# A change to a kernel

A Trainium2 kernel in raw Bass. Each change is traced through the code before it is run; then its result is given, and at the end why.

## The inputs

From the reference program:

~~~python
kernel_name = 'mk_adj_preln_d1_adj_r2_b8da49'
_drawn_inputs = setup_inputs
def setup_inputs(seed: int=0):
    np.random.seed(seed)
    _w = jnp.asarray
    def _rec_inputs():
        import jax
        import jax.numpy as jnp
        _gk = jax.random.key(seed)
        x = 7.22e-05 + 1 * jax.random.normal(jax.random.fold_in(_gk, 1), (32, 256, 1024), jnp.float32)
        _w = (1.0 + jnp.arange(256, dtype=jnp.float32)) ** (-0.5)
        _w = _w / _w.mean()
        _pij = jnp.clip(0.0078125 * _w[:, None] * _w[None, :], 0.0, 1.0)
        _a = jax.random.uniform(jax.random.fold_in(_gk, 2), (256, 256)) < _pij
        _a = jnp.logical_or(_a, jnp.swapaxes(_a, -1, -2))
        _a = jnp.logical_or(_a, jnp.eye(256, dtype=bool))
        _af = _a.astype(jnp.float32)
        _af = _af * jax.random.uniform(jax.random.fold_in(_gk, 3), (256, 256), jnp.float32, 0.05, 0.0885215)
        adj = _af
        return (x, adj)
    x, adj = _rec_inputs()
    def _L0_gnn_setup():
        import jax, jax.numpy as jnp
        import numpy as np
        B, S, N = (8, 256, 1024)
        HID = 256
        K = 8
        def _construct_adj(x, k):
            Bn, Sn, Nn = x.shape
            fv = x.mean(axis=1)
            nf = fv / jnp.linalg.norm(fv, axis=1, keepdims=True)
            sim = nf[:, :, None] * nf[:, None, :]
            kk = min(k, Nn - 1)
            _, idx = jax.lax.top_k(sim, kk + 1)
            idx = idx[..., 1:]
            b_ix = jnp.arange(Bn)[:, None, None]
            r_ix = jnp.arange(Nn)[None, :, None]
            adj = jnp.zeros((Bn, Nn, Nn), x.dtype).at[b_ix, r_ix, idx].set(1.0)
            adj = jnp.maximum(adj, jnp.swapaxes(adj, 1, 2))
            d = jnp.arange(Nn)
            adj = adj.at[:, d, d].set(1.0)
            return adj
        def _gc(x, adj, W, b):
            deg = adj.sum(axis=2, keepdims=True)
            deg = jnp.where(deg == 0, jnp.ones_like(deg), deg)
            h = x @ W.T + b
            return jnp.einsum('bij,bjh->bih', adj / deg, h)
        key = jax.random.key(seed)
        k0, k1, k2 = jax.random.split(key, 3)
        x = jax.random.normal(k0, (B, S, N), jnp.float32)
        W1 = jax.random.normal(k1, (HID, S), jnp.float32) * 0.02
        b1 = jnp.zeros((HID,), jnp.float32)
        W2 = jax.random.normal(k2, (S, HID), jnp.float32) * 0.02
        b2 = jnp.zeros((S,), jnp.float32)
        return {'x': x, 'W1': W1, 'b1': b1, 'W2': W2, 'b2': b2}
    _L0_gnn_all = _L0_gnn_setup()
    _L0_gnn_in = {k: v for k, v in _L0_gnn_all.items() if k in ('b1', 'b2')}
    del _L0_gnn_all
    return {'x': x, 'adj': adj, 'L0_gnn_b1': _L0_gnn_in['b1'], 'L0_gnn_b2': _L0_gnn_in['b2']}
def setup_inputs(seed=0):
    import zlib
    import numpy as np
    out = dict(_drawn_inputs(seed))
    spreads = {'L0_gnn_b1': (0.0, 0.555), 'L0_gnn_b2': (0.0, 0.1)}
    factors = {}
    for name, (base, spread) in spreads.items():
        noise = np.random.default_rng([zlib.crc32(name.encode()), seed]).standard_normal(out[name].shape)
        drawn = base * np.exp(spread * noise) if base else spread * noise
        out[name] = jnp.asarray(drawn.astype(out[name].dtype))
    for name, factor in factors.items():
        out[name] = (out[name] * factor).astype(out[name].dtype)
    return out
~~~

## The kernel

This version passes the check below. Parts that the changes do not touch are left out, as marked.

~~~python
import concourse.bass as bass
from concourse import mybir
from concourse.alu_op_type import AluOpType as ALU
from contextlib import ExitStack
ACT = mybir.ActivationFunctionType
AX = mybir.AxisListType
F32 = mybir.dt.float32
F16 = mybir.dt.float16
BF16 = mybir.dt.bfloat16
U32 = mybir.dt.uint32
B, S, N = 32, 256, 1024
P = 128
KC = S // P
HALF = 512
NH = N // HALF
TOPK = 8
NC = 8
NU = TOPK
U0 = 1
# ... lines 20 to 24 left out
LANES = 32
PARTS = 3
GB = P // LANES
SIZES = (4,) * 8
NG = len(SIZES)
# ... lines 30 to 39 stand in the diff
TINY = 2.0 ** -40
ROOM = 2.0 ** 14
SHRINK = 16.0
CLASS_WANT = (1, -2, 0, -3)
UMARK = 16.0
def node_class_constants():
    import numpy as np
    lanes = np.arange(P)
    cls, part, b = lanes % NC, (lanes % LANES) // NC, lanes // LANES
    live = part < PARTS
    want = np.where(live, np.array(CLASS_WANT)[cls % 4] + UMARK * (cls // 4), 99).astype(np.float32)
    neg1 = np.where(live & (part >= 1), -1, 0)
# ... lines 52 to 71 left out
C_WANT, C_NEG1, C_NEG2, C_PLAIN, C_SHUT, C_PICK = 0, 1, 2, 3, 4, 5
C_BASE = C_PICK + 64
C_ISU = C_BASE + 96
C_ALL = C_ISU + GB
def gnn_kernel(nc, x, adj_t, bias1, bias1_row, bias2_row, consts, out):
    x_v = x.rearrange("b (k p) n -> b p k n", p=P)
    out_v = out.rearrange("b (k p) n -> b p k n", p=P)
    with ExitStack() as ctx:
        def sb(name, shape, dt=F32):
            return ctx.enter_context(nc.sbuf_tensor(name, shape, dt))
        def sem(name):
            return ctx.enter_context(nc.semaphore(name))
# ... lines 84 to 89 stand in the diff
        cs = sb("cs", [P, C_ALL])
        b1 = sb("b1", [P, KC])
        b1r = sb("b1r", [P, S])
        b2r = sb("b2r", [P, S])
        ones = sb("ones", [P, P], F32)
        ones_h = sb("ones_h", [P, P], F16)
# ... lines 96 to 101 left out
        fv = sb("fv", [P, N + PAD])
        kind = sb("kind", [P, N], F16)
        onehot = sb("onehot", [P, 2, N], BF16)
        wa = onehot[:, 1].bitcast(F32).rearrange("p (k s) -> p k s", k=KC)
        top = sb("top", [P, 2, 8])
        idx = sb("idx", [P, 8], U32)
# ... lines 108 to 114 stand in the diff
        std = sb("std", [P, RB, KC])
        nw = sb("nw", [P, 6, KC])
        r0 = sb("r0", [P, RB, KC])
        rstd = sb("rstd", [P, RB, KC])
        nbias = sb("nbias", [P, RB, KC])
        s_all = sb("s_all", [P, RG, GB, KC])
        gat = sb("gat", [P, GB, NU, 2, KC], F16)
        hu = sb("hu", [P, GB, KC, NU])
# ... lines 123 to 128 left out
        q1u = sb("q1u", [P, KC, GB, NU])
        q1r = sb("q1r", [P, 2, KC, GB, LANES], F16)
# ... lines 131 to 134 left out
        acc = sb("acc", [P, 2, NH, KC, GB])
        ka = sb("ka", [P, 2, KC, GB])
        yu = sb("yu", [P, KC, GB, NU])
        ys = sb("ys", [P, KC, GB, NU])
        us = sb("us", [P, 7, KC, GB])
# ... lines 140 to 149 stand in the diff
        pm_n = pm[:, 0:96]
        pm_q = pm[:, 128:256].rearrange("p (m c) -> p m c", m=KC)
        pm_r = pm[:, 256:512]
        ps_w = ps[:, 0, 0:S]
# ... lines 154 to 156 left out
        x_in = [[sem(f"x_in{s}{k}") for k in range(KC)] for s in range(NX)]
        x_first = [[sem(f"x_first{k}{half}") for half in range(NH)] for k in range(KC)]
        stored = [sem(f"stored{s}") for s in range(NX)]
# ... lines 160 to 170 left out
        act_sums = sem("act_sums")
# ... lines 172 to 179 left out
        lo_ready = sem("lo_ready")
# ... lines 181 to 184 left out
        onehot_ready = sem("onehot_ready")
# ... lines 186 to 199 left out
        row_x = sem("row_x")
        row_a = sem("row_a")
        row_t = sem("row_t")
        row_b = sem("row_b")
        row_w = sem("row_w")
# ... lines 205 to 208 left out
        yu_put = sem("yu_put")
        late_step = sem("late_step")
        q2_ready = sem("q2_ready")
        l1_ps = sem("l1_ps")
        hi2_ready = sem("hi2_ready")
        lo2_ready = sem("lo2_ready")
        l2_ps = sem("l2_ps")
        done = sem("done")
        done_last = sem("done_last")
        def batches(g):
            return range(FIRST[g], FIRST[g] + SIZES[g])
        def is_group(g):
            return 0 <= g < NG
        def is_batch(n):
            return 0 <= n < B
        def ends(g):
            if g < 0:
                return 0
            return FIRST[g] + SIZES[g] if g < NG else B
        def front(g, q):
            if g + 1 >= NG:
                return None
# ... lines 231 to 271 stand in the diff
            dve.wait_ge(s, value)
            dve.memset(spare[:, column:column + 1], 0.0)
        block = ctx.enter_context(nc.Block())
        @block.sync
        def _(sp):
            def load(n):
                if n == 0:
                    for k in range(KC):
                        for half in range(NH):
                            cols = slice(half * HALF, (half + 1) * HALF)
                            sp.dma_start(xs[:, 0, k, cols], x_v[0, :, k, cols]).then_inc(x_first[k][half], 16)
                    return
                for k in range(KC):
                    sp.dma_start(xs[:, n % NX, k], x_v[n, :, k]).then_inc(x_in[n % NX][k], 16)
            for n in range(FIRST[1] + 1):
                load(n)
            for dst, src in ((wt[:], adj_t.rearrange("(k p) o -> p k o", p=P)), (cs[:], consts),
                             (b1[:], bias1), (b1r[:], bias1_row.to_broadcast([P, S])),
                             (b2r[:], bias2_row.to_broadcast([P, S]))):
                sp.dma_start(dst, src).then_inc(loaded, 16)
            for n in range(FIRST[1] + 1, NX):
                load(n)
            for n in range(B):
                if n == B - 1:
                    for i in range(NH * KC):
                        cols = slice(i // KC * HALF, (i // KC + 1) * HALF)
                        sp.wait_ge(done_last, i + 1)
# ... lines 299 to 305 stand in the diff
                    if m + NX < B:
                        sp.wait_ge(stored[m % NX], 16 * (m // NX + 1))
                        load(m + NX)
            for n in range(B - NX, B):
                last = NH * KC - 1 if n == B - 1 else 0
                sp.wait_ge(stored[n % NX], 16 * (n // NX + 1 + last))
        @block.tensor
        def _(pe):
            pe.wait_ge(const_ready, 5)
            def weight_sums():
                pe.wait_ge(wabs, 1)
                for k in range(KC):
                    last = pe.matmul(ps_w, ones[:], wa[:, k], start=(k == 0), stop=(k == KC - 1))
                last.then_inc(wsum, 1)
            def first_means(n):
                o = slice(LANE[n] * LANES, (LANE[n] + 1) * LANES)
                for k in range(KC):
                    for part, s in ((0, hi_ready), (1, lo_ready)):
                        pe.wait_ge(s, KC * n + k + 1)
                        for half in range(NH):
                            last = pe.matmul(means_bank(0, half)[o, :], ones_h[:, 0:LANES],
                                             hl[:, n % NHL, part, k, half * HALF:(half + 1) * HALF],
# ... lines 328 to 372 stand in the diff
                    pe.wait_ge(fv_copied, NH * g + 1)
                for k in range(KC):
                    for part in range(2):
                        for n in batches(g):
                            o = slice(LANE[n] * LANES, (LANE[n] + 1) * LANES)
                            last = pe.matmul(means_bank(g, half)[o, :], ones_h[:, 0:LANES], hl[:, n % NHL, part, k, cols],
                                             start=(k == 0 and part == 0), stop=(k == KC - 1 and part == 1))
                last.then_inc(fv_ready, 1)
            def class_sizes(g):
                pe.wait_ge(cr_ready, 2 * (g + 1))
                pe.wait_ge(row_x, 2 * g + 1)
                pe.matmul(pm_n, ones_h[:], cr[:], start=True, stop=True).then_inc(n_ready, 1)
            def pair_product(q):
                for k in range(KC):
                    for part, w in ((0, wh), (0, wl), (1, wh)):
                        last = pe.matmul(pm_r, q[:, part, k].rearrange("p b c -> p (b c)"), w[:, k],
                                         start=(k == 0 and part == 0 and w is wh), stop=(k == KC - 1 and part == 1))
                last.then_inc(row_ps, 1)
            def plain_rows(g):
                pe.wait_ge(q1r_ready, 2 * (g + 1))
                if g > 0:
                    pe.wait_ge(row_x, 2 * g)
                    pe.wait_ge(fv_copied, NH * (g + 1))
                else:
                    pe.wait_ge(fv_copied, NH)
                    pe.wait_ge(w_ready, 1)
                pair_product(q1r)
            def times_q1(g):
                pe.wait_ge(q1_ready, 4 * (g + 1))
                pe.wait_ge(nd_ready, g + 1)
                pe.wait_ge(row_x, 2 * g + 1)
                for m in range(KC):
                    for k in range(KC):
                        last = pe.matmul(pm_q[:, m], wt[:, k, m * P:(m + 1) * P], q1[:, k],
                                         start=(k == 0), stop=(k == KC - 1))
                last.then_inc(wq1_ready, 1)
            def times_q2(g):
                pe.wait_ge(q2_ready, 2 * KC * (g + 1))
                pe.wait_ge(v1_ready, KC * (g + 1))
                if is_group(g + 1):
                    pe.wait_ge(fv_copied, NH * (g + 2) if g > 0 else NH + 1)
# ... lines 414 to 420 left out
            for u in units(0, 0)[:EARLY - 1]:
                main(*u)
            plain_rows(0)
            for u in units(0, 0)[EARLY - 1:EARLY]:
                main(*u)
            class_sizes(0)
            for g in range(NG):
                us = units(g, 0) + units(g, 1)
                for i in range(0, len(us), 2):
                    for u in us[i:i + 2]:
                        if g > 0 or us.index(u) >= EARLY:
                            main(*u)
                        if g == 1 and i == 0 and u == us[0]:
# ... lines 434 to 440 stand in the diff
                        means(g + 1, i // 2 - 1)
                us = units(g, 2) + units(g, 3)
                main(*us[0])
# ... lines 444 to 446 left out
                main(*us[1])
                times_q2(g)
                main(*us[2])
                rows(*us[:2])
                main(*us[3])
                rows(*us[2:4])
# ... lines 453 to 472 left out
        def _(act):
            act.wait_ge(const_ready, 5)
            act.activation(spare[:, 6:7], eps[:], ACT.Sqrt)
            def prepare():
                act.wait_ge(scale_ready, 1)
                act.activation(wh[:], wt[:], ACT.Copy, scale=scal(S_)).then_inc(w_hi, 1)
            def root(n):
                if not is_batch(n):
                    return
                if on_scalar(n):
                    act.wait_ge(act_vars, KC * scalar_count(n))
                else:
                    act.wait_ge(mv_done, KC * by_vector(n))
                act.activation(std[:, n % RB], mv[:, n % RB, :, 1], ACT.Sqrt, bias=eps[:]
# ... lines 487 to 506 stand in the diff
                    act.activation(mv[:, n % RB, k, 1:2], sums[:, 1, k:k + 1], ACT.Copy, scale=1.0 / N
                                   ).then_inc(act_vars, 1)
            def h_chunk(n, k):
                c = KC * n + k
                if k == 0:
                    act.wait_ge(coef_ready, n + 1)
                if c >= NHF:
                    act.wait_ge(lo_ready, c - NHF + 1)
                act.activation(hf[:, c % NHF], xs[:, n % NX, k], ACT.Relu, bias=nbias[:, n % RB, k:k + 1],
                               scale=rstd[:, n % RB, k:k + 1],
                               accum_out=s_all[:, GROUP[n] % RG, LANE[n], k:k + 1]).then_inc(h_ready, 1)
            def h_hi(n, k):
# ... lines 519 to 537 stand in the diff
                if g > 1:
                    act.wait_ge(q2_ready, 2 * KC * (g - 1))
                for m in range(KC):
                    act.activation(v1[:, g % 2, m], pm_q[:, m], ACT.Relu, bias=b1[:, m:m + 1]
# ... lines 542 to 551 stand in the diff
            def class_count(g):
                act.wait_ge(onehot_ready, g + 1)
                act.activation(kind[:], onehot[:, g % 2], ACT.Copy, accum_out=count[:]).then_inc(count_ready, 1)
            def make_h(n, k):
# ... lines 556 to 558 left out
            root(0)
            h_chunk(0, 0)
            root(1)
            h_hi(0, 0)
            make_h(0, 1)
            root(2)
# ... lines 565 to 567 left out
            root(3)
# ... lines 569 to 571 left out
            root(4)
            make_h(3, 1)
            means_copy(0, 0)
            means_copy(0, 1)
            root(5)
            make_h(4, 0)
            make_h(4, 1)
            make_h(5, 0)
            prepare()
            make_h(5, 1)
            root(6)
            split_rows(0)
            y_hi(*unit(0, 0)[1:])
            y_hi(*unit(0, 1)[1:])
            make_h(6, 0)
            root(7)
            y_hi(*unit(0, 2)[1:])
            y_hi(*unit(0, 3)[1:])
            class_values(0)
            make_h(6, 1)
            y_hi(*unit(0, 4)[1:])
            y_hi(*unit(0, 5)[1:])
            make_h(7, 0)
            root(8)
            make_h(7, 1)
            y_hi(*unit(0, 6)[1:])
            y_hi(*unit(0, 7)[1:])
            means_copy(1, 0)
            means_copy(1, 1)
# ... lines 601 to 610 stand in the diff
            class_count(1)
            round_rest(2)
            make_h(9, 1)
            make_h(10, 0)
            for g in range(1, NG):
                us = units(g, 0) + units(g, 1)
                to = is_group(g + 1)
                if g == 1:
                    y_hi(*us[0][1:])
                    y_hi(*us[1][1:])
                    make_h(10, 1)
                    y_hi(*us[2][1:])
# ... lines 623 to 638 left out
                else:
# ... lines 640 to 651 left out
                    y_hi(*us[4][1:])
                    y_hi(*us[5][1:])
# ... lines 654 to 657 left out
                    y_hi(*us[6][1:])
                    y_hi(*us[7][1:])
                    make_h(n, 1)
                split_rows(2 * g + 1)
                if g == 1:
                    n = front(g, 2)
# ... lines 664 to 670 stand in the diff
                if to:
                    class_count(g + 1)
                    split_rows(2 * (g + 1))
                make_h(n, 1)
# ... lines 675 to 679 left out
        def _(pool):
# ... lines 681 to 686 left out
            def coefs(n):
# ... lines 688 to 694 left out
                pool.tensor_tensor(nw[:, 0], r, r, ALU.mult).then_inc(newton, 1)
                pool.tensor_scalar(nw[:, 1], var, EPS, 1.0, ALU.add, ALU.mult).then_inc(newton, 1)
                pool.tensor_scalar(nw[:, 4], mean, -1.0, 0.0, ALU.mult, ALU.add).then_inc(newton, 1)
                pool.wait_ge(newton, base + 2)
                pool.tensor_tensor(nw[:, 2], nw[:, 0], nw[:, 1], ALU.mult).then_inc(newton, 1)
                pool.wait_ge(newton, base + 4)
                pool.tensor_scalar(nw[:, 3], nw[:, 2], -0.5, 1.5, ALU.mult, ALU.add).then_inc(newton, 1)
                pool.wait_ge(newton, base + 5)
                pool.tensor_tensor(rstd[:, s], nw[:, 3], r, ALU.mult).then_inc(newton, 1)
                pool.wait_ge(newton, base + 6)
                pool.tensor_tensor(nbias[:, s], nw[:, 4], rstd[:, s], ALU.mult).then_inc(coef_ready, 1)
            def gather(n):
                g, j, slot = GROUP[n], LANE[n], n % NHL
# ... lines 708 to 712 left out
                with ExitStack() as regs:
                    at = [regs.enter_context(pool.register(f"at{n}_{t}")) for t in range(TOPK)]
# ... lines 715 to 719 left out
                pool.tensor_tensor(hu[:, j], hl[:, slot, 0, :, U0:U0 + NU], hl[:, slot, 1, :, U0:U0 + NU],
                                   ALU.add).then_inc(hu_ready, 1)
            def plain_q1(g):
# ... lines 723 to 725 left out
                src = s_t[:].rearrange("p b k -> p k b").unsqueeze(3).to_broadcast([P, KC, GB, PARTS])
                hi, lo = [q1r[:, part, :, :, 0:PARTS * NC].rearrange("p k b (j c) -> p k b j c", c=NC)[:, :, :, :, 0]
                          for part in range(2)]
                pool.tensor_copy(hi, src).then_inc(q1r_ready, 1)
                pool.wait_ge(q1r_ready, 2 * g + 1)
                pool.tensor_tensor(lo, src, hi, ALU.subtract).then_inc(q1r_ready, 1)
            def class_q1(g):
# ... lines 733 to 741 left out
                for src, cols in ((s_t[:], slice(0, NC, 4)), (s_u[:], slice(2, NC, 4)),
                                  (s_all[:, g % RG], slice(1, NC, 2))):
                    n = NC // cols.step
                    pool.tensor_tensor(q[:, :, :, cols],
                                       src.rearrange(kb).unsqueeze(3).to_broadcast([P, KC, GB, n]),
                                       rdeg[:, s, :, cols].unsqueeze(1).to_broadcast([P, KC, GB, n]),
                                       ALU.mult).then_inc(q1_ready, 1)
# ... lines 749 to 752 left out
                pool.tensor_scalar(rdeg9[:, s], rdeg[:, s], DEG, 1.0, ALU.mult, ALU.mult).then_inc(q1_step, 1)
                pool.tensor_scalar(kr[:], rdeg[:, s], DEG / SHRINK, scal(S_9), ALU.mult, ALU.mult).then_inc(q1_step, 1)
# ... lines 755 to 759 left out
            def class_sums(g):
                s = g % 2
                step = [STEPS * g]
                def add(o, a, b, op=ALU.add):
# ... lines 764 to 782 left out
                pool.tensor_tensor(pt[:, 4], nv[:, :, :, 3], pt[:, 1], ALU.add).then_inc(p2_ready, 1)
                pool.tensor_tensor(pt[:, 5], nv[:, :, :, 1], vk[:, :, :, 3], ALU.add).then_inc(p2_ready, 1)
                pool.wait_ge(p2_ready, 4 * g + 2)
                pool.tensor_tensor(o[:, :, :, 6], pt[:, 4], pt[:, 2], ALU.add).then_inc(p2_ready, 1)
                pool.tensor_tensor(o[:, :, :, 3], pt[:, 5], pt[:, 3], ALU.add).then_inc(p2_ready, 1)
            USTEPS = 7
            def u_nodes(g):
# ... lines 790 to 793 left out
                for m in range(KC):
                    pool.tensor_tensor(yu[:, m], v1[:, s, m, 32:64].rearrange("p (b u) -> p b u", b=GB), mask,
                                       ALU.mult).then_inc(u_step, 1)
                pool.wait_ge(u_step, base + 2)
                pool.tensor_tensor(ys[:], yu[:], rdeg9[:, s, :, 4:5].unsqueeze(1).to_broadcast(full), ALU.mult
                                   ).then_inc(u_step, 1)
                pool.tensor_tensor(us[:, 0:4].rearrange("p t k b -> p k b t"), yu[:, :, :, 0:4], yu[:, :, :, 4:8],
                                   ALU.add).then_inc(u_step, 1)
                pool.wait_ge(u_step, base + 4)
                pool.tensor_scalar(ys[:], ys[:], scal(S_9), 1.0, ALU.mult, ALU.mult).then_inc(u_step, 1)
                pool.tensor_tensor(us[:, 4:6], us[:, 0:2], us[:, 2:4], ALU.add).then_inc(u_step, 1)
# ... lines 805 to 811 stand in the diff
                pool.tensor_tensor(yhl[:, :, 1].rearrange("p b k u -> p k b u"), ys[:], hi_v, ALU.subtract
                                   ).then_inc(yhl_ready, 1)
            def put_u(n):
# ... lines 815 to 822 stand in the diff
                pool.wait_ge(p2_ready, 4 * (g + 1))
                pool.wait_ge(u_step, USTEPS * (g + 1))
                pool.wait_ge(hi2_ready, NH * ends(g))
                if g > 0:
                    pool.wait_ge(row_ps, 2 * g)
                pool.tensor_tensor(ka[:, 0], acc[:, s, 0], acc[:, s, 1], ALU.add).then_inc(late_step, 1)
                pool.tensor_tensor(o[:, :, :, 2:NC:4], o[:, :, :, 2:NC:4],
                                   us[:, 6].unsqueeze(3).to_broadcast([P, KC, GB, 2]), ALU.add
                                   ).then_inc(late_step, 1)
                pool.wait_ge(late_step, base + 1)
                pool.tensor_scalar(ka[:, 1], ka[:, 0], scal(S_9I), 1.0, ALU.mult, ALU.mult).then_inc(late_step, 1)
                pool.wait_ge(late_step, base + 3)
                pool.tensor_tensor(ka[:, 0], ka[:, 1], us[:, 6], ALU.add).then_inc(late_step, 1)
# ... lines 836 to 848 left out
                for k in range(KC):
                    pool.wait_ge(q2_ready, 2 * KC * g + k + 1)
                    pool.tensor_tensor(dst[1][k], wide[k], dst[0][k], ALU.subtract).then_inc(q2_ready, 1)
# ... lines 852 to 874 left out
            for g in range(1, NG):
                first = FIRST[g]
# ... lines 877 to 901 left out
        def _(dve):
            def stats(n, k, halves=(0, 1)):
                if n is None or not is_batch(n):
                    return
                if n > 0:
                    dve.wait_ge(x_in[n % NX][k], 16 * (n // NX + (1 if n % NX else 0)))
                for half in halves:
                    if n == 0:
                        dve.wait_ge(x_first[k][half], 16)
                    dve.bn_stats(bn[:, n % 2, k, half], xs[:, n % NX, k, half * HALF:(half + 1) * HALF]
                                 ).then_inc(stats_done, 1)
            def mean_var(n):
                if n is None or not is_batch(n):
                    return
                hold(dve, stats_done, NH * KC * by_vector(n), 0)
                for k in range(KC):
                    dve.bn_aggr(mv[:, n % RB, k], bn[:, n % 2, k].rearrange("p a c -> p (a c)")
                                ).then_inc(mv_done, 1)
            def root_inverse(n):
                if n is None or not is_batch(n):
# ... lines 922 to 924 left out
            def h_lo(n, k):
                if n is None:
                    return
                c = KC * n + k
# ... lines 929 to 942 stand in the diff
                dve.wait_ge(l2_ps, turn(2, n, half))
                i = place(2, n, half)
                if n == B - 1:
                    for m in range(KC):
                        dve.scalar_tensor_tensor(xs[:, n % NX, m, cols], bank(i, m),
                                                 scal(S_C2), xs[:, n % NX, m, cols], ALU.mult, ALU.add
                                                 ).then_inc(done_last, 1)
                    return
                for piece in pieces(i):
                    ms = slice(*piece)
                    last = dve.scalar_tensor_tensor(xs[:, n % NX, ms, cols], banks(i, piece), scal(S_C2),
                                                    xs[:, n % NX, ms, cols], ALU.mult, ALU.add)
                last.then_inc(done, 1)
            def top_a(g):
                base = TK * g
                dve.wait_ge(fv_copied, NH * (g + 1))
                dve.memset(fv[:, N:N + PAD], -1.0).then_inc(topk, 1)
                hold(dve, topk, base + 1, 1)
                dve.max(top[:, 0], fv[:]).then_inc(topk, 1)
                dve.tensor_scalar(kind[:], fv[:, 0:N], 0.0, None, ALU.is_gt).then_inc(topk, 1)
# ... lines 963 to 976 left out
            def kinds(g):
                base = TK * g
                dve.wait_ge(topk, base + 7)
                dve.scalar_tensor_tensor(kind[:], fv[:, 0:N], 0.0, kind[:], ALU.min, ALU.add).then_inc(topk, 1)
# ... lines 981 to 983 left out
            def classes(g):
                dve.wait_ge(topk, TK * (g + 1))
                if g > 1:
                    dve.wait_ge(l2_ps, NH * ends(g - 2))
                if g == 0:
                    dve.tensor_scalar(onehot[:, 0], kind[:], cs[:, C_WANT:C_WANT + 1], None, ALU.is_equal,
                                      ALU.add, accum_out=count[:]).then_inc(onehot_ready, 1)
                else:
                    dve.tensor_scalar(onehot[:, g % 2], kind[:], cs[:, C_WANT:C_WANT + 1], None, ALU.is_equal
                                      ).then_inc(onehot_ready, 1)
            def class_counts(g):
                if g == 0:
                    dve.wait_ge(onehot_ready, 1)
# ... lines 997 to 1005 left out
            def class_degrees(g):
                dve.wait_ge(n_ready, g + 1)
                dve.tensor_tensor(nd[:, g % 2], pm_n, cs[:, C_BASE:C_BASE + 96], ALU.add).then_inc(nd_ready, 1)
# ... lines 1009 to 1012 left out
            def top_sums(g):
                dve.wait_ge(gathered, TOPK * ends(g))
                dve.tensor_reduce(s_t[:], gat[:].rearrange("p b u a k -> p b k (u a)"), AX.X, ALU.add
                                  ).then_inc(sums_ready, 1)
            def u_sums(g):
                dve.wait_ge(hu_ready, ends(g))
                dve.tensor_reduce(s_u[:], hu[:], AX.X, ALU.add).then_inc(sums_ready, 1)
            def rows_x(r):
# ... lines 1021 to 1039 stand in the diff
                instruction.then_inc(scale_step, 1)
                step[0] += 1
            def settle():
                dve.wait_ge(scale_step, step[0])
            def weights_abs():
                dve.wait_ge(loaded, 16 * 5)
                dve.scalar_tensor_tensor(wa, wt[:], -1.0, wt[:], ALU.mult, ALU.max).then_inc(wabs, 1)
            def scale_bounds():
                then(dve.tensor_reduce(bound[:, 0:1], b1r[:], AX.X, ALU.max))
                then(dve.tensor_reduce(bound[:, 1:2], b1r[:], AX.X, ALU.min))
# ... lines 1050 to 1052 left out
            def scale_powers():
# ... lines 1054 to 1065 left out
                dve.tensor_scalar(scal(S_), inverse, ROOM / 2, None, ALU.mult).then_inc(scale_ready, 1)
                then(dve.tensor_scalar(scal(S_I), power, 1 / ROOM, None, ALU.mult))
            def scale_rows():
# ... lines 1069 to 1080 left out
                dve.tensor_scalar(b2r[:], b2r[:], scal(S_81), None, ALU.mult).then_inc(scale_ready, 1)
            def weights_lo():
                dve.wait_ge(w_hi, 1)
                dve.scalar_tensor_tensor(wl[:], wt[:], scal(S_), wh[:], ALU.mult, ALU.subtract).then_inc(w_ready, 1)
# ... lines 1085 to 1111 left out
            h_lo(3, 0)
            root_inverse(4)
            h_lo(3, 1)
            stats(5, 0)
            stats(5, 1)
            mean_var(5)
            top_a(0)
            root_inverse(5)
            top_b(0)
            top_c(0)
            top_d(0)
            scale_powers()
            scale_rows()
            weights_lo()
            top_e(0)
            kinds(0)
            h_lo(4, 0)
            stats(6, 0)
            top_sums(0)
            u_sums(0)
            stats(6, 1)
            mean_var(6)
            classes(0)
            class_counts(0)
            root_inverse(6)
            rows_x(0)
            h_lo(4, 1)
            rows_t(0)
            h_lo(5, 0)
            rows_w(0)
            class_degrees(0)
            inverse_degrees(0)
            stats(7, 0)
            y_lo(*unit(0, 0)[1:])
            y_lo(*unit(0, 1)[1:])
            stats(7, 1)
            mean_var(7)
            h_lo(5, 1)
            h_lo(6, 0)
            root_inverse(7)
            y_lo(*unit(0, 2)[1:])
            y_lo(*unit(0, 3)[1:])
            stats(8, 0)
            h_lo(6, 1)
            y_lo(*unit(0, 4)[1:])
            y_lo(*unit(0, 5)[1:])
            stats(8, 1)
            mean_var(8)
            h_lo(7, 0)
            root_inverse(8)
            h_lo(7, 1)
            y_lo(*unit(0, 6)[1:])
# ... lines 1164 to 1202 left out
            for g in range(1, NG):
                to, first = is_group(g + 1), FIRST[g]
# ... lines 1205 to 1335 left out
~~~

## The check

Each version is built for the chip and then run in the instruction-level simulator with its race detector on. The run must end, and the outputs must be finite and agree with the reference within bounds. A version can fail by a data race, a semaphore race, a deadlock, NaN or inf, wrong values, a read of memory that it has not written, or a refusal by the build. The simulator fills memory that was never written with NaN and refuses most reads of bytes that still belong to an earlier tile.

## Change 1, to the kernel above

~~~diff
--- before.py
+++ after.py
@@ -30,10 +30,12 @@
 FIRST = [sum(SIZES[:g]) for g in range(NG)]
 GROUP = [g for g in range(NG) for _ in range(SIZES[g])]
 LANE = [n - FIRST[GROUP[n]] for n in range(B)]
-NX, NHL, NHF = 12, 10, 3
+NX, NHL, NHF = 12, 10, 2
 RB = 8
 RG = 3
 RING = 7
+TWO = 2
+QUADS = tuple((lane, half, m) for half in range(NH) for m in range(KC) for lane in (0, TWO))
 PAIRED = ((0, 0), (1, 0), (0, 1), (1, 1), (2, 0), (3, 0), (2, 1), (3, 1))
 LAST = ((0, 0), (1, 0), (0, 1), (1, 1), (2, 0), (2, 1), (3, 0), (3, 1))
 HMAX = 32.0
@@ -84,6 +86,7 @@
         xs = sb("xs", [P, NX, KC, N])
         hl = sb("hl", [P, NHL, 2, KC, N], F16)
         hf = sb("hf", [P, NHF, N])
+        ya = sb("ya", [P, GB, 2, HALF], F16)
         wt = sb("wt", [P, KC, S])
         wh = sb("wh", [P, KC, S], F16)
         wl = sb("wl", [P, KC, S], F16)
@@ -108,7 +111,6 @@
         count = sb("count", [P, 1])
         cr = sb("cr", [P, 96], F16)
         bn = sb("bn", [P, 2, KC, 2, 6])
-        junk = sb("junk", [P, N], BF16)
         mv = sb("mv", [P, RB, KC, 2])
         sums = sb("sums", [P, 2, KC])
         minus = sb("minus", [P, KC])
@@ -140,10 +142,11 @@
         yhl = sb("yhl", [P, GB, 2, KC, NU], F16)
         kr = sb("kr", [P, GB, NC])
         q2 = sb("q2", [P, 2, KC, GB, LANES], F16)
-        rx = sb("rx", [P, S])
-        ra = sb("ra", [P, S], BF16)
-        rt = sb("rt", [P, S])
-        rb = sb("rb", [P, S], BF16)
+        scratch = sb("scratch", [P, 3 * S])
+        rx, rt = scratch[:, 0:S], scratch[:, S:2 * S]
+        ra = scratch[:, 2 * S:5 * S // 2].bitcast(BF16)
+        rb = scratch[:, 5 * S // 2:3 * S].bitcast(BF16)
+        junk = scratch[:, 0:2 * S].bitcast(BF16)
         lw = sb("lw", [P, 2, S], BF16)
         ps = ctx.enter_context(nc.psum_tensor("ps", [P, RING, HALF], F32))
         pm = ctx.enter_context(nc.psum_tensor("pm", [P, HALF], F32))
@@ -231,41 +234,54 @@
             n = max(ends(g + 1) - 1, 0) + q
             stop = max(ends(g + 2) - 1, 0) if g + 2 < NG else B
             return n if n < stop else None
-        def order(g, layer):
-            return LAST if g == NG - 1 and layer == 2 else PAIRED
+        def order(g):
+            return LAST if g == NG - 1 else PAIRED
         def unit(g, i):
             of = NH * SIZES[g]
-            layer, u = (1, i) if i < of else (2, i - of)
-            lane, half = order(g, layer)[u]
-            return layer, FIRST[g] + lane, half
+            if i < of:
+                lane, half, m = QUADS[i]
+                return 1, FIRST[g] + lane, half, m
+            lane, half = order(g)[i - of]
+            return 2, FIRST[g] + lane, half
         def units(g, q):
             return [unit(g, i) for i in range(q * SIZES[g], (q + 1) * SIZES[g])] if is_group(g) else []
-        def turn(layer, n, half):
+        def turn(layer, n, half, m=0):
             g = GROUP[n]
-            return NH * FIRST[g] + order(g, layer).index((LANE[n], half)) + 1
-        def both(layer, n):
-            return max(turn(layer, n, half) for half in range(NH))
-        def place(layer, n, half):
+            if layer == 1:
+                return NH * FIRST[g] + QUADS.index((LANE[n] // TWO * TWO, half, m)) + 1
+            return NH * FIRST[g] + order(g).index((LANE[n], half)) + 1
+        def both(n):
+            return max(turn(2, n, half) for half in range(NH))
+        def place(layer, n, half, m=0):
             g = GROUP[n]
-            return NH * FIRST[g] + (layer - 1) * NH * SIZES[g] + turn(layer, n, half) - 1
+            return NH * FIRST[g] + (layer - 1) * NH * SIZES[g] + turn(layer, n, half, m) - 1
         def unit_of_place(i):
             g = max(k for k in range(NG) if 2 * NH * FIRST[k] <= i)
             return unit(g, i - 2 * NH * FIRST[g])
-        def bank(i, m):
-            return ps[:, (KC * i + m) % RING]
+        def bank(i, e):
+            return ps[:, (TWO * i + e) % RING]
         def pieces(i):
-            first = KC * i % RING
-            return [(0, 1), (1, 2)] if first == RING - 1 else [(0, KC)]
+            first = TWO * i % RING
+            return [(0, 1), (1, 2)] if first == RING - 1 else [(0, TWO)]
         def banks(i, piece):
-            first = (KC * i + piece[0]) % RING
+            first = (TWO * i + piece[0]) % RING
             return ps[:, first:first + piece[1] - piece[0]]
         SPARE = NH * SIZES[0] + 2
+        def y_at(n, part, half, m, count=1):
+            slots = slice(n % NHL, n % NHL + count) if count > 1 else n % NHL
+            lanes = slice(LANE[n], LANE[n] + count) if count > 1 else LANE[n]
+            if m == 0 and half == 0:
+                return ya[:, lanes, part]
+            cols = slice(0, HALF) if m == 0 else slice(half * HALF, (half + 1) * HALF)
+            return hl[:, slots, part, m, cols]
         def means_bank(g, half):
             if g == 0 and half == 1:
                 return ps[:, RING - 1]
             return bank(SPARE, 0) if g == 1 and half == 1 else pm[:]
         def on_scalar(n):
             return n in (NX - 2, NX - 1) or n >= NX and n == ends(GROUP[n]) - 1
+        def on_scalar_in(g):
+            return sum(on_scalar(n) for n in range(min(FIRST[g] + NX, B)))
         def by_vector(n):
             return sum(not on_scalar(m) for m in range(n + 1))
         def hold(dve, s, value, column):
@@ -299,7 +315,7 @@
                         sp.dma_start(out_v[n, :, i % KC, cols], xs[:, n % NX, i % KC, cols]
                                      ).then_inc(stored[n % NX], 16)
                     break
-                sp.wait_ge(done, both(2, n))
+                sp.wait_ge(done, both(n))
                 sp.dma_start(out_v[n], xs[:, n % NX]).then_inc(stored[n % NX], 16)
                 last = n == ends(GROUP[n]) - 1
                 for m in ([] if n == FIRST[GROUP[n]] else [n - 1]) + ([n] if last else []):
@@ -328,45 +344,56 @@
                                              start=(k == 0 and part == 0), stop=(k == KC - 1 and part == 1))
                             if n == FIRST[1] - 1 and k == KC - 1 and part == 1:
                                 last.then_inc(fv_ready, 1)
-            def main(layer, n, half):
-                slot, cols = n % NHL, slice(half * HALF, (half + 1) * HALF)
-                i = place(layer, n, half)
-                if layer == 1:
-                    pe.wait_ge(lo_ready, KC * (n + 1))
-                else:
-                    pe.wait_ge(lo2_ready, turn(1, n, half))
+            def main(layer, n, half, rows_of=None):
+                cols = slice(half * HALF, (half + 1) * HALF)
+                i = place(layer, n, half, rows_of or 0)
+                if layer == 2:
+                    pe.wait_ge(lo2_ready, turn(1, n, half, KC - 1))
                     if half == 0:
-                        pe.wait_ge(yu_put, n + 1)
+                        pe.wait_ge(yu_put, KC * (n + 1))
                 if i == 0:
                     pe.wait_ge(w_ready, 1)
-                for m in range(KC):
-                    if i == SPARE and m == 0:
+                for e in range(TWO):
+                    batch, m = (n + e, rows_of) if layer == 1 else (n, e)
+                    if layer == 1:
+                        pe.wait_ge(lo_ready, KC * (batch + 1))
+                    if i == SPARE and e == 0:
                         pe.wait_ge(fv_copied, 2 * NH)
-                    was = (KC * i + m - RING) // KC
+                    was = (TWO * i + e - RING) // TWO
                     if was >= 0:
                         of = unit_of_place(was)
                         pe.wait_ge(lo2_ready if of[0] == 1 else done, turn(*of))
                     o = slice(m * P, (m + 1) * P)
                     for k in range(KC):
                         for w, part in ((wh, 0), (wh, 1), (wl, 0)):
-                            pe.matmul(bank(i, m), w[:, k, o], hl[:, slot, part, k, cols],
+                            src = (hl[:, batch % NHL, part, k, cols] if layer == 1 else y_at(n, part, half, k))
+                            pe.matmul(bank(i, e), w[:, k, o], src,
                                       start=(k == 0 and w is wh and part == 0), stop=False)
+            def class_rows(bank, layer, n, half, m):
+                at = slice(LANE[n] * LANES, (LANE[n] + 1) * LANES)
+                return pe.matmul(bank, lw[at, layer - 1, m * P:(m + 1) * P],
+                                 onehot[at, GROUP[n] % 2, half * HALF:(half + 1) * HALF], start=False, stop=True)
+            def rows1(*them):
+                g = GROUP[them[0][1]]
+                pe.wait_ge(row_w, 2 * g + 1)
+                pe.wait_ge(onehot_ready, g + 1)
+                for layer, n, half, m in them:
+                    for e in range(TWO):
+                        last = class_rows(bank(place(layer, n, half, m), e), layer, n + e, half, m)
+                    last.then_inc(l1_ps, 1)
             def rows(*them):
-                layer, g = them[0][0], GROUP[them[0][1]]
-                pe.wait_ge(row_w, 2 * g + layer)
-                pe.wait_ge(onehot_ready, g + 1)
+                g = GROUP[them[0][1]]
+                pe.wait_ge(row_w, 2 * g + 2)
                 for m in range(KC):
                     for layer, n, half in them:
-                        at = slice(LANE[n] * LANES, (LANE[n] + 1) * LANES)
-                        last = pe.matmul(bank(place(layer, n, half), m), lw[at, layer - 1, m * P:(m + 1) * P],
-                                         onehot[at, g % 2, half * HALF:(half + 1) * HALF], start=False, stop=True)
+                        last = class_rows(bank(place(layer, n, half), m), layer, n, half, m)
                         if m == KC - 1:
-                            last.then_inc(l1_ps if layer == 1 else l2_ps, 1)
+                            last.then_inc(l2_ps, 1)
             def means(g, half):
                 cols = slice(half * HALF, (half + 1) * HALF)
                 pe.wait_ge(lo_ready, KC * ends(g))
                 if g == 1 and half == 1:
-                    pe.wait_ge(lo2_ready, turn(*unit_of_place((KC * SPARE - RING) // KC)))
+                    pe.wait_ge(lo2_ready, turn(*unit_of_place((TWO * SPARE - RING) // TWO)))
                 elif half == 0:
                     pe.wait_ge(v1_ready, KC * g)
                 else:
@@ -434,7 +461,7 @@
                             class_sizes(1)
                         if g == 1 and i == 6:
                             means(2, us.index(u) - i)
-                    rows(*us[i:i + 2])
+                    rows1(*us[i:i + 2])
                     if i == (2 if g < 2 else 0):
                         times_q1(g)
                     if g > 1 and i in (2, 4) and is_group(g + 1):
@@ -487,20 +514,21 @@
                                ).then_inc(std_ready, 1)
             def scalar_count(n):
                 return n + 1 - by_vector(n)
-            def scalar_stats(n):
+            def scalar_stats(n, r):
                 if not is_batch(n):
                     return
+                act.wait_ge(row_w, r)
                 done_before = scalar_count(n) - 1
                 for k in range(KC):
                     act.wait_ge(x_in[n % NX][k], 16 * (n // NX + 1))
-                    act.activation(junk[:], xs[:, n % NX, k], ACT.Copy, accum_out=sums[:, 0, k:k + 1]
+                    act.activation(junk, xs[:, n % NX, k], ACT.Copy, accum_out=sums[:, 0, k:k + 1]
                                    ).then_inc(act_sums, 1)
                     act.wait_ge(act_sums, 2 * KC * done_before + k + 1)
                 act.activation(mv[:, n % RB, :, 0], sums[:, 0], ACT.Copy, scale=1.0 / N).then_inc(act_means, 1)
                 act.activation(minus[:], sums[:, 0], ACT.Copy, scale=-1.0 / N).then_inc(act_means, 1)
                 act.wait_ge(act_means, 2 * (done_before + 1))
                 for k in range(KC):
-                    act.activation(junk[:], xs[:, n % NX, k], ACT.Square, bias=minus[:, k:k + 1],
+                    act.activation(junk, xs[:, n % NX, k], ACT.Square, bias=minus[:, k:k + 1],
                                    accum_out=sums[:, 1, k:k + 1]).then_inc(act_sums, 1)
                     act.wait_ge(act_sums, 2 * KC * done_before + KC + k + 1)
                 for k in range(KC):
@@ -519,19 +547,19 @@
                 c = KC * n + k
                 act.wait_ge(h_ready, c + 1)
                 if n >= NHL:
-                    act.wait_ge(l2_ps, both(2, n - NHL))
+                    act.wait_ge(l2_ps, both(n - NHL))
                 act.activation(hl[:, n % NHL, 0, k], hf[:, c % NHF], ACT.Copy).then_inc(hi_ready, 1)
             def means_copy(g, half):
                 act.wait_ge(fv_ready, NH * g + half + 1)
                 if half == 0 and g > 0:
                     act.wait_ge(topk, TK * g)
                 act.activation(fv[:, half * HALF:(half + 1) * HALF], means_bank(g, half), ACT.Copy).then_inc(fv_copied, 1)
-            def y_hi(n, half):
-                i, g = place(1, n, half), GROUP[n]
-                act.wait_ge(l1_ps, turn(1, n, half))
-                for m in range(KC):
-                    last = act.activation(hl[:, n % NHL, 0, m, half * HALF:(half + 1) * HALF], bank(i, m),
-                                          ACT.Relu, accum_out=acc[:, g % 2, half, m, LANE[n]:LANE[n] + 1])
+            def y_hi(n, half, m):
+                i, g = place(1, n, half, m), GROUP[n]
+                act.wait_ge(l1_ps, turn(1, n, half, m))
+                for e in range(TWO):
+                    last = act.activation(y_at(n + e, 0, half, m), bank(i, e),
+                                          ACT.Relu, accum_out=acc[:, g % 2, half, m, LANE[n] + e:LANE[n] + e + 1])
                 last.then_inc(hi2_ready, 1)
             def class_values(g):
                 act.wait_ge(wq1_ready, g + 1)
@@ -542,10 +570,10 @@
                                    ).then_inc(v1_ready, 1)
             def round_rows(r):
                 act.wait_ge(row_x, r + 1)
-                act.activation(ra[:], rx[:], ACT.Copy).then_inc(row_a, 1)
+                act.activation(ra, rx, ACT.Copy).then_inc(row_a, 1)
             def round_rest(r):
                 act.wait_ge(row_t, r + 1)
-                act.activation(rb[:], rt[:], ACT.Copy).then_inc(row_b, 1)
+                act.activation(rb, rt, ACT.Copy).then_inc(row_b, 1)
             def split_rows(r):
                 round_rows(r)
                 round_rest(r)
@@ -601,10 +629,10 @@
             make_h(8, 0)
             split_rows(1)
             make_h(8, 1)
-            scalar_stats(10)
+            scalar_stats(10, 2)
             root(9)
             root(10)
-            scalar_stats(11)
+            scalar_stats(11, 2)
             root(11)
             make_h(9, 0)
             round_rows(2)
@@ -664,7 +692,7 @@
                     make_h(n, 0)
                     make_h(n, 1)
                 root(FIRST[g] + 10)
-                scalar_stats(FIRST[g] + 11)
+                scalar_stats(FIRST[g] + 11, 2 * g + 2)
                 root(FIRST[g] + 11)
                 n = front(g, 3)
                 make_h(n, 0)
@@ -805,7 +833,7 @@
                 pool.wait_ge(u_step, base + 6)
                 pool.tensor_tensor(us[:, 6], us[:, 4], us[:, 5], ALU.add).then_inc(u_step, 1)
                 if g > 0:
-                    pool.wait_ge(yu_put, FIRST[g])
+                    pool.wait_ge(yu_put, KC * FIRST[g])
                 hi_v = yhl[:, :, 0].rearrange("p b k u -> p k b u")
                 pool.tensor_copy(hi_v, ys[:]).then_inc(yhl_ready, 1)
                 pool.wait_ge(yhl_ready, 2 * g + 1)
@@ -815,8 +843,9 @@
                 g = GROUP[n]
                 if n == FIRST[g]:
                     pool.wait_ge(yhl_ready, 2 * (g + 1))
-                pool.wait_ge(lo2_ready, turn(1, n, 0))
-                pool.tensor_copy(hl[:, n % NHL, :, :, U0:U0 + NU], yhl[:, LANE[n]]).then_inc(yu_put, 1)
+                pool.wait_ge(lo2_ready, turn(1, n, 0, KC - 1))
+                pool.tensor_copy(ya[:, LANE[n], :, U0:U0 + NU], yhl[:, LANE[n], :, 0]).then_inc(yu_put, 1)
+                pool.tensor_copy(hl[:, n % NHL, :, 1, U0:U0 + NU], yhl[:, LANE[n], :, 1]).then_inc(yu_put, 1)
             LATE = 6
             def late_sums(g):
                 s, base, o = g % 2, LATE * g, p2
@@ -929,14 +958,14 @@
                 dve.wait_ge(hi_ready, c + 1)
                 dve.tensor_tensor(hl[:, n % NHL, 1, k], hf[:, c % NHF], hl[:, n % NHL, 0, k], ALU.subtract
                                   ).then_inc(lo_ready, 1)
-            def y_lo(n, half):
-                cols = slice(half * HALF, (half + 1) * HALF)
-                dve.wait_ge(hi2_ready, turn(1, n, half))
-                i = place(1, n, half)
+            def y_lo(n, half, m):
+                dve.wait_ge(hi2_ready, turn(1, n, half, m))
+                i = place(1, n, half, m)
                 for piece in pieces(i):
-                    ms = slice(*piece)
-                    last = dve.scalar_tensor_tensor(hl[:, n % NHL, 1, ms, cols], banks(i, piece), 0.0,
-                                                    hl[:, n % NHL, 0, ms, cols], ALU.max, ALU.subtract)
+                    first, count = n + piece[0], piece[1] - piece[0]
+                    out = banks(i, piece) if count > 1 else bank(i, piece[0])
+                    last = dve.scalar_tensor_tensor(y_at(first, 1, half, m, count), out, 0.0,
+                                                    y_at(first, 0, half, m, count), ALU.max, ALU.subtract)
                 last.then_inc(lo2_ready, 1)
             def final(n, half):
                 cols = slice(half * HALF, (half + 1) * HALF)
@@ -1021,19 +1050,21 @@
                 if r == 0:
                     dve.wait_ge(scale_ready, 3)
                 dve.wait_ge(row_ps, r + 1)
+                if r > 0 and r % 2 == 0:
+                    dve.wait_ge(act_sums, 2 * KC * on_scalar_in(r // 2 - 1))
                 if r % 2 == 0:
-                    dve.tensor_tensor(rx[:], pm_r, b1r[:], ALU.add).then_inc(row_x, 1)
+                    dve.tensor_tensor(rx, pm_r, b1r[:], ALU.add).then_inc(row_x, 1)
                 else:
-                    dve.scalar_tensor_tensor(rx[:], pm_r, SHRINK, b2r[:], ALU.mult, ALU.add).then_inc(row_x, 1)
+                    dve.scalar_tensor_tensor(rx, pm_r, SHRINK, b2r[:], ALU.mult, ALU.add).then_inc(row_x, 1)
             def rows_t(r):
                 dve.wait_ge(row_a, r + 1)
-                dve.scalar_tensor_tensor(rt[:], ra[:], cs[:, C_NEG1:C_NEG1 + 1], rx[:], ALU.mult, ALU.add
+                dve.scalar_tensor_tensor(rt, ra, cs[:, C_NEG1:C_NEG1 + 1], rx, ALU.mult, ALU.add
                                          ).then_inc(row_t, 1)
             def rows_w(r):
                 dve.wait_ge(row_b, r + 1)
                 if r > 1:
                     dve.wait_ge(l1_ps if r % 2 == 0 else l2_ps, NH * FIRST[r // 2])
-                dve.scalar_tensor_tensor(lw[:, r % 2], rb[:], cs[:, C_NEG2:C_NEG2 + 1], rt[:],
+                dve.scalar_tensor_tensor(lw[:, r % 2], rb, cs[:, C_NEG2:C_NEG2 + 1], rt,
                                          ALU.mult, ALU.add).then_inc(row_w, 1)
             step = [0]
             def then(instruction):
~~~

### Trace

1. Hunks in order.
- Constants: `NHF` goes from 3 to 2; `TWO` and `QUADS` are added.
- Buffers: `ya` [P, 4, 2, 512] F16 is new. The separate `junk`, `rx`, `ra`, `rt`, `rb` become views of `scratch` [P, 768] F32.
- Helpers: layer 1 units become (pair, half, m). `turn`, `place`, `both`, `bank`, `pieces`, `banks` are adapted; `y_at` and `on_scalar_in` are new.
- SP: waits on `both(n)`.
- PE: `main` is rewritten, with `class_rows`, `rows1`, `rows`, and the SPARE wait in `means`.
- ACT: `scalar_stats(n, r)` waits `row_w`; `h_hi` uses `both(n - NHL)`; `y_hi` works per quad; `ra`/`rb` become plain views.
- Pool: `put_u` makes two copies, two increments of `yu_put`.
- DVE: `y_lo` works per quad; `rows_x` waits `act_sums`.

2. `NHF = 2` alters the `hf` ring. In `h_chunk`: `if c >= NHF: act.wait_ge(lo_ready, c - NHF + 1)`, with `c = KC * n + k`. The writer reuses slot `c % 2`, whose last reader is `h_lo` of chunk c-2.
- First trips: c=0 and c=1 have no wait. c=2 waits `lo_ready` 1, which is chunk 0's `h_lo`.
- Slot protection is therefore right: c=10 writes slot 0 after chunk 8's reader.
The remaining question is whether the tighter wait fits the fixed order of instructions on ACT and DVE.

3. ACT's printed order, uninterrupted, is `make_h(3, 1)`, `means_copy(0, 0)`, `means_copy(0, 1)`, `root(5)`, `make_h(4, 0)`, `make_h(4, 1)`, `make_h(5, 0)`, `prepare()`, `make_h(5, 1)`. The body of `make_h` is left out. The opening `h_chunk(0, 0)`, `root(1)`, `h_hi(0, 0)`, `make_h(0, 1)` indicates it issues the chunk it names. Needed counts:
- (4,0): c=8 needs `lo_ready` 7.
- (4,1): c=9 needs 8.
- (5,0): c=10 needs 10-2+1 = 9. With `NHF` 3 it needed 8.
- (5,1): c=11 needs 10. With `NHF` 3 it needed 9.

4. DVE's printed order, also uninterrupted, is `h_lo(3, 0)`, `root_inverse(4)`, `h_lo(3, 1)`, `stats(5, ...)`, `mean_var(5)`, `top_a(0)`, `root_inverse(5)`, `top_b(0)` to `top_d(0)`, `scale_powers()`, `scale_rows()`, `weights_lo()`, `top_e(0)`, `kinds(0)`, `h_lo(4, 0)`. Each `h_lo` adds one to `lo_ready`, so after `h_lo(3, 1)` (chunk 7) the count is 8. The ninth increment comes from `h_lo(4, 0)`, which stands behind `weights_lo()`.

5. `weights_lo` begins `dve.wait_ge(w_hi, 1)`. The printed producer is in ACT's `prepare`: `act.activation(wh[:], ...).then_inc(w_hi, 1)`. That call stands behind `make_h(5, 0)`.
- ACT at chunk 10 waits for `lo_ready >= 9`, which only DVE's `h_lo(4, 0)` gives.
- DVE at `weights_lo` waits for `w_hi >= 1`, which only ACT's `prepare()` gives.
The Trainium skill's page "PSUM — Partial Sum Buffer" calls the ScalarE and VectorE queues strict FIFO, so neither stream passes its blocked wait. No hunk edits these call lists. Could an omitted line supply the ninth count? It would have to run `h_lo` on chunk 8 a second time, before its printed call, and `h_lo` also waits `hi_ready` in chunk order. The cycle is closed. With depth 3, chunk 10 needed only 8 and `prepare()` was reached, which agrees with the passing version.

6. Quads next. `QUADS` has 8 entries, equal to `NH * SIZES[g]` = 8: (0,0,0), (2,0,0), (0,0,1), (2,0,1), (0,1,0), (2,1,0), (0,1,1), (2,1,1). Does a layer 1 output overwrite an input still wanted?
- Half 0, m 0 goes to `ya`.
- Half 0, m 1 goes to `hl[..., 1, 0:512]`, after both m's of half 0 have read it.
- Half 1, m 0 goes to `hl[..., 0, 0:512]`, half 0 being finished.
- Half 1, m 1 goes to `hl[..., 1, 512:1024]`, after the last reader.
Layer 2 reads the same places through `y_at`. The overwrites are ordered by `l1_ps`.

7. Paired slots: n is even at each quad, so `n % 10` is at most 8 and `slots` stays within 10. Shapes with count 2 are [P, 2, 512] on all operands; with count 1, `bank` gives [P, 512] against a [P, 512] `y_at`. Bank ring at i=4, e=0: (8-7)//2 = 0, the unit that held bank 1; i=3, e=1: 7-7 = 0, unit 0. Last place 127: bank 254 % 7 = 2, `was` = 123, a layer 2 place guarded by `done`. These waits name the previous owner.

8. `ya` has no second buffer. Group g+1's `y_hi` waits `l1_ps`, raised after its own matmuls, which PE issues after group g's layer 2 mains. The same PSUM page says MATMULs start and complete in program order, so the old reads are over. Some layer 2 calls lie in left-out lines.

9. `put_u` waits `lo2_ready` at `turn(1, n, 0, 1)`: 3 for lanes 0 and 1, 4 for lanes 2 and 3. Both m's of half 0 are written by then. Two increments per batch match `KC * (n + 1)` and `KC * FIRST[g]`.

10. `scratch`: `junk` covers words 0 to 511, the bytes of `rx` and `rt`. `scalar_stats(10, 2)` waits `row_w` 2, after `rows_w(1)` has read `rt`. `rows_x(2)` waits `act_sums` 2·2·`on_scalar_in(0)` = 4·2 = 8, four per batch for 10 and 11. ACT issues `round_rows(2)` only after both, so this adds no cycle in the printed order. Space: `ya` adds 8 KiB; dropping one `hf` slot returns 4 KiB; `scratch` is 3 KiB against 3 KiB of rows plus 2 KiB of `junk`. Net growth is 2 KiB; the full total cannot be formed.

11. The forecast: the quad layout and aliases hold where printed, but the shorter `hf` ring makes ACT at chunk 10 and DVE in `weights_lo` wait on each other. This happens on every schedule, during group 0, before any layer 1 main can run (`w_ready` is never raised). A hang is expected first.

Verdict before the run: it deadlocks (chance of passing: 3 in 100).

### Result

The version deadlocked.

~~~text
DeadlockException: Deadlock detected!
simulate(): machine quiescent with 32 timeline(s) still parked — deadlock:
  core 0 I-280: parked on SemWait { wait: SyncWait { sync_type: semaphore, id: 147, ant_name: Some("w_ready"), wait_mode: sem_ge_imm, wait_value: Some(1), wait_reg: None }, receive_overhead_ns: 12 }
  core 0 I-3184: parked on SemWait { wait: SyncWait { sync_type: semaphore, id: 160, ant_name: Some("lo_ready"), wait_mode: sem_ge_imm, wait_value: Some(9), wait_reg: None }, receive_overhead_ns: 8 }
[cut]
~~~

## Trying a fix

Step 5 names this fault: `lo_ready` 9 is chunk 10's wait, `w_ready` 1 the starved first `main`; the rest is cut. `prepare()` must precede chunk 10. Chunk 11 likely repeats the slip: its `lo_ready` 10 stands behind `root_inverse(6)`, so `root(6)` must precede it. Depth 2 stays.

~~~diff
--- before.py
+++ after.py
@@ -605,8 +605,8 @@
             make_h(4, 0)
             make_h(4, 1)
+            prepare()
             make_h(5, 0)
-            prepare()
+            root(6)
             make_h(5, 1)
-            root(6)
             split_rows(0)
             y_hi(*unit(0, 0)[1:])
~~~

`prepare()` needs only `scale_ready`, which stands before `weights_lo()`, and `root(6)` only `mean_var(6)`, which follows `h_lo(4, 0)`. Chunks 10 and 11 then get their counts, and chunks 12 to 17 find theirs in the printed order. No space is added. The risk lies in left-out DVE calls from chunk 16 on, where the shallower ring or the new `row_w` wait in `scalar_stats` may close another cycle. Chance of passing: 57 in 100.

The patched version passed the check.

The run confirms that this order ends with correct values in the simulator; the patched version was not run on a chip. It cures the deadlock and keeps `NHF` = 2. Moving `root(6)` rests on a guess at the left-out body of `root_inverse`, and no run tested that move alone. `make_h(5, 1)` now also stands behind the wait for `mean_var(6)`, which DVE issues ahead of the `h_lo(4, 1)` that chunk 11 needs in any case. Placing `h_lo(4, 0)` ahead of `weights_lo()` on DVE would be another cut of the first cycle.

## Why change 1 failed

Where two in-order queues wait on each other, a refill may not stand ahead of the instruction that the supplier of its slot needs first. In the original kernel depth 3 protected the same call order, since chunk 10 needed one increment fewer.

The rule comes from the code's counts plus the Trainium skill's page "PSUM — Partial Sum Buffer", on strict FIFO queues. A chip would hang as well.

The trace in hindsight. Step 5 decided the case, from the counts in steps 3 and 4, and both the message and the pass of the patched version bear it out. Step 3 inferred the left-out body of `make_h` from the opening calls, and the parked wait agrees. It also recorded that chunk 11 needs 10, but no later step followed that past `root_inverse(6)` and `root(6)`, where a second cycle is likely; no run shows that cycle by itself. The patched version keeps the code of steps 6 to 10, so its pass supports them in the simulator. It also shows that the left-out layer 2 calls, on which step 8 rests, raise no fault there, and that the buffers fit, which step 10 left open.

To carry over. When a ring shared by two in-order queues loses a slot, recompute the count each refill waits for, and check that the increment supplying it does not stand behind a wait on something the refilling queue issues later.
